# A change to a kernel

A Trainium2 kernel in raw Bass. Each change is traced through the code before it is run; then its result is given, and at the end why.

## The inputs

The reference program's inputs, by name, type and shape:

~~~text
L0_attn_x: float32 [4, 512, 256]
L0_attn_Wqkv: float32 [256, 768]
L0_attn_bqkv: float32 [768]
L0_attn_Wout: float32 [256, 256]
L0_attn_bout: float32 [256]
L0_ffn_gate_w: float32 [8, 256]
L0_ffn_gate_b: float32 [8]
L0_ffn_w1: float32 [8, 512, 256]
L0_ffn_b1: float32 [8, 512]
L0_ffn_w2: float32 [8, 256, 256]
L0_ffn_b2: float32 [8, 256]
L1_attn_Wq: float32 [256, 256]
L1_attn_bq: float32 [256]
L1_attn_Wk: float32 [128, 256]
L1_attn_bk: float32 [128]
L1_attn_Wv: float32 [128, 256]
L1_attn_bv: float32 [128]
L1_attn_Wo: float32 [256, 256]
L1_attn_bo: float32 [256]
L1_attn_rand_matrix: float32 [8, 16]
L1_ffn_W1: float32 [1024, 256]
L1_ffn_W2: float32 [256, 1024]
L1_ffn_W3: float32 [1024, 256]
~~~

## The kernel

This version passes the check below. Parts that the changes do not touch are left out, as marked.

~~~python
from contextlib import ExitStack
import numpy as np
import concourse.bass as bass
from concourse import mybir
ALU = mybir.AluOpType
ACT = mybir.ActivationFunctionType
F32 = mybir.dt.float32
F32R = mybir.dt.float32r
F16 = mybir.dt.float16
U32 = mybir.dt.uint32
I32 = mybir.dt.int32
AX_X = mybir.AxisListType.X
P = 128
BATCH, SEQ, D = 4, 512, 256
TOKENS = BATCH * SEQ
TILES = TOKENS // P
BATCH_P = P // BATCH
BT = SEQ // P
KC = D // P
EPS = 1e-5
E, I = 8, 256
# ... lines 22 to 24 left out
H, HD = 16, 16
# ... lines 26 to 30 left out
LIVE = (2 * TOKENS + E * (P - 1)) // P
PAIRS = -(-LIVE // 2)
# ... lines 33 to 35 left out
GATE_P = 32
# ... lines 37 to 40 left out
EARLY = E // 2 + 1
# ... lines 42 to 62 left out
class Norm:
# ... lines 64 to 69 left out
        self.rstd_done = s("rstd_done")
# ... lines 71 to 88 left out
    def stats_first(self, b, tiles, x_block):
        for i in tiles:
            self.nc.vector.bn_stats(self.g.bn6[:, self.slot(b), i, :], x_block(i))
    def stats_last(self, dve, b, tiles, x_block):
        nc, g, q = self.nc, self.g, self.slot(b)
        for i in tiles:
# ... lines 95 to 108 left out
    def normalise_tiles(self, b, tiles, x_block):
        nc, g, q = self.nc, self.g, self.slot(b)
        for i in tiles:
            last = nc.vector.tensor_scalar(self.xn()[:, q, i, :], x_block(i), g.bn2[:, q, i, 0:1],
                                           g.rstd[:, q, i:i + 1], ALU.subtract, ALU.mult)
        return last
    def rstd(self, pool, b):
# ... lines 116 to 120 left out
        nc.gpsimd.tensor_tensor(g.rstd[:, q, :], g.var_eps[:, q, :], g.neg_half[:, 0:BT], ALU.pow) \
            .then_inc(self.rstd_done, 1)
    def rstd_and_shift(self, pool, b, minus_mean, shift, shift_done):
# ... lines 124 to 129 left out
        nc.gpsimd.tensor_tensor(g.rstd[:, q, :], g.var_eps[:, q, :], g.neg_half[:, 0:BT], ALU.pow) \
            .then_inc(self.rstd_done, 1)
        pool.wait_ge(self.rstd_done, b + 1)
        nc.gpsimd.tensor_tensor(shift[:, q, :], minus_mean[:, q, :], g.rstd[:, q, :], ALU.mult) \
            .then_inc(shift_done, 1)
    def normalise_by_scalar(self, act, b, x_block, shift, shift_done):
        nc, g, q = self.nc, self.g, self.slot(b)
        act.wait_ge(shift_done, b + 1)
        for i in range(BT):
            last = nc.scalar.activation(self.xn()[:, q, i, :], x_block(i), ACT.Identity,
                                        bias=shift[:, q, i:i + 1], scale=g.rstd[:, q, i:i + 1])
        last.then_inc(self.xn_done, 1)
    def normalise(self, dve, b, x_block):
        nc, g, q = self.nc, self.g, self.slot(b)
        dve.wait_ge(self.rstd_done, b + 1)
        if not isinstance(b, int) or b >= self.slots:
            dve.wait_ge(self.turned, b - self.slots + 1)
        for i in range(BT):
            last = nc.vector.tensor_scalar(self.xn()[:, q, i, :], x_block(i), g.bn2[:, q, i, 0:1],
                                           g.rstd[:, q, i:i + 1], ALU.subtract, ALU.mult)
        last.then_inc(self.xn_done, 1)
    def turn(self, pe, b, banks, taken=None):
        nc, g, q = self.nc, self.g, self.slot(b)
        pe.wait_ge(self.xn_done, b + 1)
        if not isinstance(b, int) or b >= self.slots:
            pe.wait_ge(taken or self.lo_done, b - self.slots + 1)
        for k in range(KC):
            for i in range(BT):
                last = nc.tensor.transpose(g.ps[:, banks + k, i * P:(i + 1) * P],
                                           self.xn()[:, q, i, k * P:(k + 1) * P], g.ident[:, :])
        last.then_inc(self.turned, 1)
# ... lines 161 to 168 left out
class Choice:
    def __init__(self, nc, sem, g, norm, xt_of, banks):
        self.nc, self.g, self.norm, self.xt_of, self.banks = nc, g, norm, xt_of, banks
# ... lines 172 to 187 left out
    def choose(self, dve, b, bank):
        nc, g = self.nc, self.g
        mine = slice(b * BT, (b + 1) * BT)
        dve.wait_ge(self.logits_ready, b + 1)
        nc.vector.tensor_tensor(g.logits[:, mine, :],
                                g.ps[:, bank, 0:BT * E].rearrange("p (t e) -> p t e", e=E),
                                g.gate_b[:, :].unsqueeze(1).to_broadcast([P, BT, E]), ALU.add) \
            .then_inc(self.logits_added, 1)
        dve.wait_ge(self.logits_added, b + 1)
        for t in range(b * BT, (b + 1) * BT):
            last = nc.vector.max(g.top[:, t, :], g.logits[:, t, :])
        last.then_inc(self.top_done, 1)
        dve.wait_ge(self.top_done, b + 1)
        for t in range(b * BT, (b + 1) * BT):
            last = nc.vector.max_index(g.top_at[:, t, :], g.top[:, t, :], g.logits[:, t, :])
        last.then_inc(self.at_done, 1)
def program(nc, ins, out):
    with ExitStack() as ctx:
# ... lines 206 to 208 left out
        g.ps = ctx.enter_context(nc.psum_tensor("ps", [P, 8, 512], F32))
# ... lines 210 to 217 left out
        g.rstd = sb("rstd", [P, BATCH, BT])
# ... lines 219 to 229 left out
        g.gate_w = sb("gate_w", [P, KC, GATE_P])
        g.gate_b = sb("gate_b", [P, E])
        g.iota = sb("iota", [P, E])
        g.logits = sb("logits", [P, TILES, E])
        g.top = sb("top", [P, TILES, 8])
        g.top_at = sb("top_at", [P, TILES, 8], U32)
        g.low_dram = nc.dram_tensor("low_weights", (E // 2, P, REC_W1 + REC_W2), F32, kind="Internal").ap()
# ... lines 237 to 241 left out
        g.back = nc.alloc_sbuf_tensor_at("back", [P, BATCH, 2, BT, D], F32, offset=nc.sbuf_base + 2 * 3 * D * 4)
        g.back_here = [sem(f"back_here{b}") for b in range(BATCH)]
        g.back_half = sem("back_half")
        g.w_early = nc.alloc_sbuf_tensor_at("w_early", [P, E, REC_W1 + REC_W2], F32R,
                                            offset=nc.sbuf_base + E * (REC_W1 + REC_W2) * 4)
# ... lines 247 to 249 left out
        with ExitStack() as first:
            g.wqkv = upper(first, "wqkv", [P, KC, 3 * D])
            g.wout = upper(first, "wout", [P, KC, D])
# ... lines 253 to 256 left out
        ahead = lambda n, q, shape: nc.alloc_sbuf_tensor_at(f"{n}{q % 2}", shape, F32R, offset=nc.sbuf_top - (q + 1) * one)
# ... lines 258 to 261 left out
        f.xn = nc.alloc_sbuf_tensor_at("xn", [P, 2, BT, D], F32, offset=f.base)
        f.xt = [nc.alloc_sbuf_tensor_at(f"xt{q}", [P, 2, KC, SEQ], F32R, offset=f.base + (q + 1) * 8192) for q in range(2)]
        f.back = nc.alloc_sbuf_tensor_at("back1", [P, 3, 2, BT, D], F32, offset=f.base + 42 * 1024)
# ... lines 265 to 280 left out
        f.norm = Norm(nc, sem, g, "fea_norm", 2)
# ... lines 282 to 301 left out
class Region:
    def __init__(self, nc, ctx, name, size):
        self.nc, self.name = nc, name
        self.base = self.at = nc.sbuf_base
        self.end = self.base + size
        ctx.enter_context(nc.sbuf_tensor(name, [P, size // 4], F32))
    def __call__(self, name, shape, dt=F32):
        tensor = self.nc.alloc_sbuf_tensor_at(f"{self.name}_{name}", shape, dt, offset=self.at)
        self.at += -(-(2 if dt == F16 else 4) * int(np.prod(shape[1:])) // 32) * 32
        assert self.at <= self.end, (self.name, name, self.at - self.end)
        return tensor
    def again(self):
        self.at = self.base
def constants(nc, pool, g, done, gate_cleared):
    nc.gpsimd.memset(g.gate_w[:, :, :], 0.0).then_inc(gate_cleared, 1)
# ... lines 317 to 326 left out
    nc.gpsimd.iota(g.ahead[:, :], [[1, P]], base=0, channel_multiplier=-1, **exact).then_inc(done, 1)
    pool.wait_ge(done, 1)
    nc.gpsimd.tensor_scalar(g.strict[:, :], g.ahead[:, :], 0.0, None, ALU.is_gt)
    nc.gpsimd.tensor_scalar(g.minus_low[:, :], g.row[:, :], float(LO_ROW), -1.0, ALU.is_ge, ALU.mult).then_inc(done, 1)
    pool.wait_ge(done, 2)
    nc.gpsimd.tensor_scalar(g.row_e[:, :], g.minus_low[:, :], float(LO_ROW), None, ALU.mult).then_inc(done, 1)
    pool.wait_ge(done, 3)
    nc.gpsimd.tensor_tensor(g.row_e[:, :], g.row_e[:, :], g.row[:, :], ALU.add).then_inc(done, 1)
# ... lines 335 to 341 left out
        last = nc.vector.scalar_tensor_tensor(out=g.x[:, t, :], in0=f.back[:, b % 3, r, i, :],
                                              scalar=g.route[:, r, t:t + 1], in1=g.x[:, t, :],
                                              op0=ALU.mult, op1=ALU.add)
    last.then_inc(f.combined, 1)
def experts_stage(nc, g, ins, which, x_dram, f):
    with ExitStack() as ctx:
# ... lines 348 to 353 left out
        if which == 0:
# ... lines 355 to 357 left out
            offset = sb("offset", [P, TILES, E])
            free_yet = lambda name, at, shape: nc.alloc_sbuf_tensor_at(f"{tag}_{name}", shape, F16, offset=nc.sbuf_top + at)
# ... lines 360 to 363 left out
        top_atf = sb("top_atf", [P, TILES, 2])
# ... lines 365 to 368 left out
        pos = sb("pos", [P, 2, 2 * TILES])
# ... lines 370 to 379 left out
        AHEAD = 3
# ... lines 381 to 412 left out
        pick = narrow("pick", [P, 2, TILES, E])
# ... lines 414 to 416 left out
        spot = narrow("spot", [P, 2, TILES, E])
# ... lines 418 to 431 left out
        else:
            rec_here = g.early_here[0:E // 2] + [sem(f"rec_here{e}") for e in range(E // 2, E)]
            low_here = g.early_here[E // 2:] + [sem(f"low_here{e}") for e in range(EARLY, E)]
        if which == 0:
            low_stored = sem("low_stored")
        LOADED = E // 2 if which == 1 else 0
# ... lines 438 to 440 left out
        hi_split, lo_split, zeroed = sem("hi_split"), sem("lo_split"), sem("zeroed")
# ... lines 442 to 446 left out
        routed, margin_done, route_done, chosen_done = (
            sem("routed"), sem("margin_done"), sem("route_done"), sem("chosen_done"))
# ... lines 449 to 451 left out
        gathered = [sem(f"gathered{s}") for s in range(AHEAD)]
        scattered = [sem(f"scattered{s}") for s in range(2)]
        x_turned, xhi_done, xlo_done, h_ready = sem("x_turned"), sem("xhi_done"), sem("xlo_done"), sem("h_ready")
        sig_done, gate_done, y_done, y_turned = sem("sig_done"), sem("gate_done"), sem("y_done"), sem("y_turned")
        yhi_done, ylo_done, o_ready, out_done = sem("yhi_done"), sem("ylo_done"), sem("o_ready"), sem("out_done")
        if which == 0:
            norm = Norm(nc, sem, g, "norm", BATCH)
            gate_cleared, gate_here, sums_ps, sums_out, offset_done = (
                sem("gate_cleared"), sem("gate_here"), sem("sums_ps"), sem("sums_out"), sem("offset_done"))
            rows_turned, rows_copied, logits_done = norm.turned, norm.hi_done, norm.lo_done
            gate_ps, gate_out, gate_turned, chosen_by = sem("gate_ps"), sem("gate_out"), sem("gate_turned"), sem("chosen_by")
            xt_of = lambda b: xt[b // 2][:, b % 2, :, :]
        split = lambda t, name: [(t[0][:, k, :], t[1][:, k, :], ins[name][:, k, :]) for k in range(KC)]
        flat = lambda ap: ap.rearrange("p a n -> p (a n)")
        if which == 0:
            jobs = split(g.wqkv, "wqkv") + split(g.wout, "wout")
        else:
            jobs = [(flat(had_r[:, :, :]), later[:, 0:2 * P], flat(ins["had"]))]
            for at in (slice(0, HC // 2), slice(HC // 2, HC)):
                jobs.append((flat(part[0][:, at, :]), flat(part[1][:, at, :]), flat(ins["w2"][:, at, :])))
# ... lines 472 to 476 left out
        h_part = lambda j, half: g.ps[:, 2 * (j % 2):2 * (j % 2) + size(j), :].rearrange(
            "p i (c h f) -> p i c h f", c=IC, h=2)[:, :, :, half, :]
# ... lines 479 to 481 left out
        o_bank = lambda j: g.ps[:, 7 if j < PAIRS - 1 else 0, 0:size(j) * D]
# ... lines 483 to 486 left out
        def _(sp):
            if which == 0:
                for b in range(BATCH):
                    sp.dma_start(g.x[:, b * BT:(b + 1) * BT, :], x_dram[:, b * BT:(b + 1) * BT, :]) \
                        .then_inc(x_here[b], 16)
                    if b == 0:
                        sp.dma_start(g.ident[:, :], ins["ident"]).then_inc(consts, 16)
                        sp.wait_ge(gate_cleared, 1)
                        sp.dma_start(g.gate_w[:, :, 0:E], ins["gate_w"]).then_inc(gate_here, 16)
            def record(e):
                to = f32(w[1 if e < E - LOADED else 0][:, e, :])
                sp.dma_start(to, ins["moe"][e][:, 0:REC_W1 + REC_W2]).then_inc(rec_here[e], 16)
            def stored_low(e):
                sp.dma_start(f32(w[1][:, e, :]), g.low_dram[e - E // 2]).then_inc(low_here[e - E // 2], 16)
# ... lines 501 to 519 left out
            else:
                biases()
                for e in range(E - LOADED, E):
# ... lines 523 to 531 left out
            for j, (hi, _, source) in enumerate(jobs):
# ... lines 533 to 536 left out
                if which == 0 and j == len(jobs) - 1:
                    sp.wait_ge(lo_split, E)
# ... lines 539 to 541 left out
                if which == 1 and j == 1:
                    for b in range(BATCH):
                        mine = slice(b * BT, (b + 1) * BT)
                        sp.dma_start(g.x[:, mine, :], by_sixteens(g.turned_dram[0])[:, mine, :]).then_inc(x_here[b], 16)
            if which == 1:
                sp.dma_start(w3_raw[:, :, :], ins["w3"]).then_inc(w3_here, 16)
            for j in range(PAIRS - 2, PAIRS):
# ... lines 549 to 551 left out
            if which == 0:
                for half, here in ((0, g.back_half), (1, g.back_here[0])):
                    tiles = slice(2 * half, 2 * half + 2)
                    for r in range(2):
                        sp.dma_start(g.back[:, 0, r, tiles, :],
                                     by_tiles(g.made_dram[r * TOKENS:(r + 1) * TOKENS, :], 0)[:, tiles, :]).then_inc(here, 16)
            for b in range(BATCH if which == 1 else 0):
                if b >= 3:
                    sp.wait_ge(f.combined, 2 * (b - 2))
                for r in range(2):
                    rows = g.made_dram[r * TOKENS:(r + 1) * TOKENS, :]
                    mine = by_sixteens(rows)[:, b * BT:(b + 1) * BT, :]
                    sp.dma_start(f.back[:, b % 3, r, :, :], mine).then_inc(f.back_here[b % 3], 16)
        @block.gpsimd
        def _(pool):
            if which == 0:
                constants(nc, pool, g, pool_const, gate_cleared)
# ... lines 569 to 571 left out
            def offsets(b):
# ... lines 573 to 576 left out
                mine = offset[:, b * BT:(b + 1) * BT, :]
                nc.gpsimd.tensor_tensor(mine, gate_sums[:, :].unsqueeze(1).to_broadcast([P, BT, E]),
                                        shift[:, b, :].unsqueeze(2).to_broadcast([P, BT, E]), ALU.mult) \
                    .then_inc(offset_done, 1)
                pool.wait_ge(offset_done, 2 * b + 1)
                nc.gpsimd.tensor_tensor(mine, mine, g.gate_b[:, :].unsqueeze(1).to_broadcast([P, BT, E]), ALU.add) \
                    .then_inc(offset_done, 1)
# ... lines 584 to 597 left out
            at = lambda q, n: bass.IndirectOffsetOnAxis(ap=index[:, q, n:n + 1], axis=0)
            def gather(j):
                if j >= AHEAD:
                    pool.wait_ge(x_turned, j - AHEAD + 1)
                for i in range(size(j)):
                    nc.gpsimd.indirect_dma_start(out=xs[:, j % AHEAD, i, :], out_offset=None, in_=g.xn_dram[:, :],
                                                 in_offset=at(0, 2 * j + i)).then_inc(gathered[j % AHEAD], 16)
            def scatter(j):
                pool.wait_ge(out_done, j + 1)
                for i in range(size(j)):
                    nc.gpsimd.indirect_dma_start(out=g.made_dram[:, :], out_offset=at(1, 2 * j + i),
                                                 in_=made[:, j % 2, i, :], in_offset=None) \
                        .then_inc(scattered[j % 2], 16)
            for j in range(AHEAD):
                gather(j)
            for j in range(PAIRS + 2):
                if j + AHEAD < PAIRS:
                    gather(j + AHEAD)
                if j >= 2:
                    scatter(j - 2)
            if which == 1:
                f.first_norm.rstd(pool, 0)
        @block.tensor
        def _(pe):
# ... lines 622 to 626 left out
            if which == 0:
# ... lines 628 to 642 left out
                def gates(b):
# ... lines 644 to 646 left out
                    for k in range(KC):
                        last = nc.tensor.matmul(g.ps[k * GATE_P:(k + 1) * GATE_P, b, :], g.gate_w[:, k, :],
                                                xt_of(b)[:, k, :], start=True, stop=True)
                    last.then_inc(gate_ps, 1)
                def turn_gates(b):
                    pe.wait_ge(gate_out, b + 1)
                    for i in range(BT):
                        both = slice(0, KC * GATE_P)
                        last = nc.tensor.transpose(g.ps[:, b, i * KC * GATE_P:(i + 1) * KC * GATE_P],
                                                   by_gate[both, b % 2, i * P:(i + 1) * P], g.ident[both, both])
                    last.then_inc(gate_turned, 1)
# ... lines 658 to 703 left out
            def turn(j):
                pe.wait_ge(gathered[j % AHEAD], landed(j, AHEAD))
                for i in range(size(j)):
                    for k in range(KC):
                        last = nc.tensor.transpose(x_bank(j)[:, (i * KC + k) * P:(i * KC + k + 1) * P],
                                                   xs[:, j % AHEAD, i, k * P:(k + 1) * P], g.ident[:, :])
                last.then_inc(x_turned, 1)
            def low_half_of(n):
                pe.wait_ge(lo_split, due[n])
# ... lines 713 to 718 stand in the diff
                                     start=True, stop=False)
                    for k in range(KC):
# ... lines 721 to 728 stand in the diff
                last.then_inc(h_ready, 1)
            def first(j, mine=None, between=None):
                mine = mine or [expert(2 * j + i) for i in range(size(j))]
                pe.wait_ge(xlo_done, j + 1)
                if j >= 2:
                    pe.wait_ge(y_done, j - 1)
                for i in range(size(j)):
                    n = 2 * j + i
                    if i and between:
                        between()
                    nc.tensor.matmul(h_bank(j, i), owner_row[:, n:n + 1].to_broadcast([P, P]), b1_row[:, :],
                                     start=True, stop=False)
                    for k in range(KC):
                        weight = lambda q: w[q][:, bass.ds(mine[i], 1), k * 2 * I:(k + 1) * 2 * I]
                        for a, c in ((0, 0), (1, 0), (0, 1)):
                            last = nc.tensor.matmul(h_bank(j, i), xb[a][:, j % 2, i, k, :], weight(c),
                                                    start=False, stop=(k == KC - 1 and c == 1))
                last.then_inc(h_ready, 1)
                return mine
# ... lines 748 to 756 left out
            def second(j, mine=None):
                mine = mine or [expert(2 * j + i) for i in range(size(j))]
                pe.wait_ge(ylo_done, j + 1)
                if 0 < j < PAIRS - 1:
                    pe.wait_ge(out_done, j)
                for i in range(size(j)):
                    n = 2 * j + i
                    nc.tensor.matmul(o_bank(j)[:, i * D:(i + 1) * D], owner_row[:, n:n + 1].to_broadcast([P, P]),
                                     b2_row[:, :], start=(i == 0), stop=False, skip_group_check=True)
                    for c in range(IC):
                        weight = lambda q: w[q][:, bass.ds(mine[i], 1), REC_W1 + c * D:REC_W1 + (c + 1) * D]
# ... lines 768 to 770 left out
                last.then_inc(o_ready, 1)
            ahead_of = [expert(n) for n in range(2)]
            if which == 0:
                due = [nc.tensor.value_load(halves_due[0:1, n:n + 1], min_val=1, max_val=E) for n in range(4)]
# ... lines 775 to 791 stand in the diff
                        low_half_of(2)
                        low_half_of(3)
                    elif j == 2 and which == 0:
                        pe.wait_ge(lo_split, E)
                    kept.append(first(j, mine))
                if 1 <= j < PAIRS - 1:
                    turn(j + 1)
                if 1 <= j <= PAIRS:
                    turn_y(j - 1)
                if j >= PAIRS - 1:
                    second(j - 2, kept[j - 2 - PAIRS])
                elif j >= 2:
                    second(j - 2)
            if which == 1:
                pe.wait_ge(later_lo, len(jobs))
                pe.wait_ge(y_done, PAIRS)
                for o in range(HC):
                    if o == HC - 2:
                        pe.wait_ge(out_done, PAIRS)
# ... lines 811 to 818 left out
                f.first_norm.turn(pe, 0, 0)
        @block.scalar
        def _(act):
            def high(e):
                act.wait_ge(rec_here[e], 16)
                raw = w[1 if e < E - LOADED else 0]
                nc.scalar.activation(w[0][:, e, :], f32(raw[:, e, :]), ACT.Copy).then_inc(hi_split, 1)
# ... lines 826 to 830 left out
            def tables():
                if which == 0:
                    act.wait_ge(pool_const, 1)
                nc.scalar.activation(blocks_of[:, :, :], g.blocks[:, :].unsqueeze(2).to_broadcast([P, NB, 2 * TILES]),
                                     ACT.Copy)
                nc.scalar.activation(rows_of[:, :, :], g.column[:, :].unsqueeze(2).to_broadcast([P, P, TILES]),
# ... lines 837 to 847 left out
            def copy_gates(b):
                act.wait_ge(gate_ps, b + 1)
                if b >= 2:
                    act.wait_ge(gate_turned, b - 1)
                both = slice(0, KC * GATE_P)
# ... lines 853 to 911 left out
            for j in range(PAIRS + 2):
                if j + 1 < PAIRS:
                    high_x(j + 1)
                if j < PAIRS:
                    sigmoid(j)
                if 1 <= j <= PAIRS:
# ... lines 918 to 922 left out
            if which == 1:
                act.wait_ge(w3_here, 16)
                act.wait_ge(later_lo, len(jobs))
                act.wait_ge(y_done, PAIRS)
# ... lines 927 to 932 left out
        def _(dve):
# ... lines 934 to 937 left out
            def low_weights(e):
                dve.wait_ge(hi_split, e + 1)
                nc.vector.tensor_tensor(w[1][:, e, :], f32(w[1][:, e, :]), f32(w[0][:, e, :]), ALU.subtract) \
# ... lines 941 to 965 stand in the diff
                    nc.vector.tensor_tensor(equal, value, top[:, :, r:r + 1].to_broadcast(some), ALU.is_equal) \
                        .then_inc(chosen_by, 1)
                    dve.wait_ge(chosen_by, done + 2)
                    nc.vector.scalar_tensor_tensor(out=numbered, in0=equal, scalar=-float(E),
                                                   in1=g.iota[:, :].unsqueeze(1).to_broadcast(some),
                                                   op0=ALU.mult, op1=ALU.add).then_inc(chosen_by, 1)
# ... lines 972 to 994 stand in the diff
                                               in1=Y_BANK, op0=ALU.mult, op1=ALU.add).then_inc(b_row, 1)
                nc.vector.scalar_tensor_tensor(out=b2_row[:, :], in0=f32(b2_hi[:, :]), scalar=g.minus_low[:, :],
                                               in1=b2_src[:, :], op0=ALU.mult, op1=ALU.add).then_inc(b_row, 1)
            if which == 0:
                normalise_and_choose()
            if which == 1:
                nc.vector.tensor_tensor(margin[:, :], g.top[:, :, 1], g.top[:, :, 0], ALU.subtract).then_inc(margin_done, 1)
                nc.vector.tensor_copy(top_atf[:, :, :], g.top_at[:, :, 0:2]).then_inc(routed, 1)
                dve.wait_ge(routed, 1)
                for r in range(2):
                    last = nc.vector.tensor_tensor(pick[:, r, :, :], top_atf[:, :, r:r + 1].to_broadcast([P, TILES, E]),
                                                   g.iota[:, :].unsqueeze(1).to_broadcast([P, TILES, E]), ALU.is_equal)
                last.then_inc(routed, 1)
            dve.wait_ge(routed, 2)
            nc.vector.tensor_tensor(chosen[:, :, :], pick[:, 0, :, :], pick[:, 1, :, :], ALU.add) \
                .then_inc(chosen_done, 1)
            nc.vector.memset(count[:, 3, :], 1.0)
            if which == 0:
                nc.vector.tensor_tensor(margin[:, :], top_atf[:, :, 1], top_atf[:, :, 0], ALU.subtract) \
# ... lines 1014 to 1037 left out
            nc.vector.tensor_tensor(place[:, :, :], place[:, :, :], starts.unsqueeze(2).to_broadcast([P, E, TILES]),
                                    ALU.add).then_inc(routed, 1)
            dve.wait_ge(routed, 12)
            for r in range(2):
                last = nc.vector.tensor_tensor(spot[:, r, :, :], pick[:, r, :, :],
# ... lines 1043 to 1045 left out
            nc.vector.tensor_reduce(pos[:, 0, :], spot[:, :, :, :].rearrange("p r t e -> p (r t) e"), AX_X, ALU.add) \
                .then_inc(routed, 1)
            dve.wait_ge(routed, 14)
            nc.vector.tensor_scalar(pos[:, 1, :], pos[:, 0, :], -(P - 1) / 2, ROUND_P, ALU.add, ALU.add) \
                .then_inc(routed, 1)
            dve.wait_ge(routed, 15)
            nc.vector.tensor_scalar(pos_block[:, :], pos[:, 1, :], ROUND_P, None, ALU.subtract).then_inc(routed, 1)
            dve.wait_ge(routed, 16)
            nc.vector.tensor_tensor(pos_row[:, :], pos[:, 0, :], pos_block[:, :], ALU.subtract)
            dve.wait_ge(tables_done, 1)
            nc.vector.tensor_tensor(slot_is[:, :, :], blocks_of[:, :, :],
                                    pos_block[:, :].unsqueeze(1).to_broadcast([P, NB, 2 * TILES]), ALU.is_equal) \
                .then_inc(routed, 1)
            dve.wait_ge(routed, 17)
            nc.vector.tensor_tensor(slot_token[:, :, :], slot_is[:, :, :],
                                    g.token[:, :].unsqueeze(1).to_broadcast([P, NB, 2 * TILES]), ALU.mult)
            for r in range(2):
                mine = slice(r * TILES, (r + 1) * TILES)
# ... lines 1064 to 1070 stand in the diff
            slots = g.ps[:, 1, 0:NB]
            nc.vector.tensor_scalar(index_f[:, 0, :], slots, 0.0, float(TOKENS + 1), ALU.is_lt, ALU.mult)
            nc.vector.tensor_scalar(index_f[:, 6, :], slots, 0.0, float(REAL + 1), ALU.is_lt, ALU.mult)
            nc.vector.scalar_tensor_tensor(out=index_f[:, 1, :], in0=slots, scalar=0.0, in1=g.stand_in[:, :],
# ... lines 1075 to 1087 left out
            nc.vector.tensor_tensor(past[:, :, :], g.blocks[:, :].unsqueeze(2).to_broadcast([P, NB, E]),
                                    ends.unsqueeze(1).to_broadcast([P, NB, E]), ALU.is_ge).then_inc(routed, 1)
# ... lines 1090 to 1093 left out
            dve.wait_ge(routed, 23)
            nc.vector.tensor_copy(owner_i[:, :], owner[:, :])
            if which == 0:
                nc.vector.tensor_scalar(halves_due[:, :], owner[:, :], 1.0, None, ALU.add)
# ... lines 1098 to 1104 stand in the diff
                dve.wait_ge(xhi_done, j + 1)
                nc.vector.tensor_tensor(xb[1][:, j % 2, 0:size(j), :, :].rearrange("p i k s -> p (i k s)"), x_bank(j),
                                        f32(xb[0][:, j % 2, 0:size(j), :, :]).rearrange("p i k s -> p (i k s)"),
                                        ALU.subtract).then_inc(xlo_done, 1)
# ... lines 1109 to 1123 left out
                                        f32(yb[0][:, j % 2, 0:size(j), :, :]).rearrange("p i c s -> p (i c s)"),
                                        ALU.subtract).then_inc(ylo_done, 1)
            def low_later(j):
                dve.wait_ge(later_hi, j + 1)
# ... lines 1128 to 1140 stand in the diff
                    product(j)
                if 1 <= j <= PAIRS:
                    low_y(j - 1)
# ... lines 1144 to 1163 left out
def attention_stage(nc, g, ins):
    with ExitStack() as ctx:
# ... lines 1166 to 1215 left out
        norm = Norm(nc, sem, g, "norm", BATCH)
        after = Norm(nc, sem, g, "after", 2)
# ... lines 1218 to 1223 left out
        SHIFTED = ((0,), (1,), (2, 3))
# ... lines 1225 to 1237 left out
        def at_step(t, offset):
            return [m for m, (_, begin) in enumerate(AFTER) if begin is not None and t == begin + offset]
# ... lines 1240 to 1242 left out
        def _(sp):
# ... lines 1244 to 1258 left out
            def place_shift(w):
                sp.wait_ge(q_out, w + CARRY + 1)
                for a in range(2):
                    at = 64 * a + 3 * HD
                    sp.dma_start(f32(qt[at:at + 1, w % 4, :]), f32(qt[at + 1:at + 2, (w + CARRY) % 4, :])) \
# ... lines 1264 to 1288 left out
        def _(pool):
# ... lines 1290 to 1295 left out
            norm.rstd(pool, 0)
            pool.wait_ge(consts, CONSTS)
            def biased(b):
# ... lines 1299 to 1301 left out
                nc.gpsimd.tensor_tensor(rows, rows, bout[:, :].unsqueeze(1).to_broadcast([P, BT, D]), ALU.add) \
                    .then_inc(x_biased, 1)
            def swapped(n):
# ... lines 1305 to 1309 left out
                for s in range(2):
                    last = nc.gpsimd.tensor_tensor(
                        dst[:, :, s, :], src[:, :, 1 - s, :],
                        rope_s[:, n % BT, s * HALF:(s + 1) * HALF].unsqueeze(1).to_broadcast([P, 2 * H, HALF]),
                        ALU.mult)
                last.then_inc(b_done, 1)
            def low(n):
# ... lines 1317 to 1319 left out
                for s, (stack, hi, lo) in enumerate(((q_stack, 0, 1), (k_stack, 0, 2))):
# ... lines 1321 to 1334 left out
            norm.rstd(pool, 1)
            for t in range(ALL + LAG + 1):
# ... lines 1337 to 1340 left out
                if front < BATCH:
# ... lines 1342 to 1359 left out
                    elif u == 20 and b + 2 < BATCH:
                        norm.rstd(pool, b + 2)
                if t in RSTD_AT:
                    after.rstd(pool, RSTD_AT[t])
            after.rstd(pool, BATCH - 1)
        @block.tensor
        def _(pe):
# ... lines 1367 to 1386 left out
            def project_v(b, i, bank):
                for q, (k, a, c) in enumerate(STEPS_K):
# ... lines 1389 to 1391 left out
            def project_b_v():
                pe.wait_ge(bv_lo_done, 1)
                for q, (k, a, c) in enumerate(STEPS_K):
# ... lines 1395 to 1397 left out
            def turn_stack(w, stack, bank, done):
# ... lines 1399 to 1403 left out
                last.then_inc(done, 1)
# ... lines 1405 to 1416 left out
            def scores(t):
# ... lines 1418 to 1421 left out
                for a in range(2):
                    if t:
                        pe.wait_ge(max_done, 2 * t + a - 1)
                    at, col = slice(64 * a, 64 * a + 3 * HD), 0
                    for i in SCORES[step]:
                        n = (i + 1) * P
                        last = nc.tensor.matmul(g.ps[:, a, col:col + n], qt[at, w % 4, i * P:n], kt[at, w % 4, 0:n],
# ... lines 1429 to 1431 left out
            def shifted(t):
# ... lines 1433 to 1435 left out
                for a in range(2):
                    if t:
                        pe.wait_ge(exp_done, 2 * t + a - 1)
                    at, col = slice(64 * a, 64 * a + 3 * HD + 1), 0
                    for j in SHIFTED[step]:
                        n = SEQ - j * P
                        last = nc.tensor.matmul(g.ps[:, 2 + a, col:col + n], kt[at, w % 4, j * P:(j + 1) * P],
                                                qt[at, w % 4, j * P:SEQ], start=True, stop=True)
# ... lines 1444 to 1479 left out
            def project_half(b, half, bank):
                pe.wait_ge(clo_done, 2 * b + 2)
                steps = [(k, a, c) for k in range(KC) for a, c in ((0, 0), (0, 1), (1, 0))]
                for i in range(2):
                    t = 2 * half + i
                    for q, (k, a, c) in enumerate(steps):
# ... lines 1486 to 1488 left out
            def project_last(k, half, bank):
                pe.wait_ge(clo_done, 2 * LAST + k + 1)
                for i in range(2):
                    t = 2 * half + i
# ... lines 1493 to 1498 left out
            def turn_after(m):
# ... lines 1500 to 1505 left out
                after.turn(pe, m, bank_of(m), after.hi_done)
# ... lines 1507 to 1661 left out
        def _(act):
# ... lines 1663 to 1704 left out
            def exponentials(t):
                w, step = t // STEPS, t % STEPS
                n = sum(SEQ - j * P for j in SHIFTED[step])
                at = part(SHIFTED[step][0])
# ... lines 1709 to 1800 left out
        def _(dve):
            tiles = lambda b: (lambda i: g.x[:, b * BT + i, :])
            def normalise(b):
                dve.wait_ge(norm.rstd_done, b + 1)
# ... lines 1805 to 1810 left out
            def low_x(b, k, bank):
                dve.wait_ge(xhi_done, 2 * b + k + 1)
                nc.vector.tensor_tensor(xt[1][:, k, :], g.ps[:, bank, :], f32(xt[0][:, k, :]), ALU.subtract) \
                    .then_inc(xlo_done, 1)
# ... lines 1815 to 1856 left out
            def normalise_group(q, bank):
# ... lines 1858 to 1862 left out
                mine = inv_sum[:, q, :].rearrange("p (i c) -> p i c", i=BT)
                nc.vector.reciprocal(mine, sums[:, :, :, HD]).then_inc(inv_done, 1)
# ... lines 1865 to 1872 left out
            def add(b, half, bank):
                dve.wait_ge(x_biased, b + 1)
                dve.wait_ge(out_ps, 2 * b + half + 1)
# ... lines 1876 to 1885 left out
            def after_piece(m, piece):
# ... lines 1887 to 1892 left out
                elif piece == BT + 2:
                    dve.wait_ge(after.rstd_done, m + 1)
                    may_overwrite(m)
                    after.normalise_tiles(m, range(0, 2), tiles(m))
                elif piece == BT + 3:
                    after.normalise_tiles(m, range(2, BT), tiles(m)).then_inc(after.xn_done, 1)
# ... lines 1899 to 1901 left out
            def add_back(b, half):
# ... lines 1903 to 1906 left out
                for r in range(2):
                    if r:
                        dve.wait_ge(combined, 4 * b + 2 * half + 1)
# ... lines 1910 to 2028 left out
            for half in range(2):
                add(LAST, half, 2 + half)
                dve.wait_ge(x_added, 2 * LAST + half + 1)
# ... lines 2032 to 2035 left out
            dve.wait_ge(after.rstd_done, BATCH)
            may_overwrite(LAST)
            after.normalise_tiles(LAST, range(BT), tiles(LAST)).then_inc(after.xn_done, 1)
            choice.choose(dve, LAST, bank_of(LAST) + 1)
def hadamard_stage(nc, g, ins, which, out, stored, f):
    with ExitStack() as ctx:
# ... lines 2042 to 2060 left out
        norm = f.first_norm if which == 0 else f.next_norm
# ... lines 2062 to 2070 left out
        def _(sp):
# ... lines 2072 to 2089 left out
            if which == 1:
                rows = out.rearrange("b s d -> (b s) d")
                for m in range(BATCH):
                    sp.wait_ge(x_added, m + 1)
                    tiles = slice(m * BT, (m + 1) * BT)
# ... lines 2095 to 2125 left out
        def _(pe):
            def turn(b):
                if b >= 2:
                    pe.wait_ge(x_added, b - 1)
                norm.turn(pe, b, pair(b))
            def first(n):
                b, c = n // HC, n % HC
                if n >= 2:
                    pe.wait_ge(y_done, n - 1)
                if c == 0:
                    pe.wait_ge(norm.lo_done, b + 1)
                for half, w in enumerate((g.w1, g.w3)):
                    for k in range(KC):
                        for q, (a, low) in enumerate(((0, 0), (0, 1), (1, 0))):
                            last = nc.tensor.matmul(g.ps[:, bank(n, half), :], w[a][:, k, c * P:(c + 1) * P],
                                                    xt[low][:, b % 2, k, :], start=(k == 0 and q == 0),
                                                    stop=(k == KC - 1 and q == 2))
                last.then_inc(both_ps, 1)
            def second(n):
# ... lines 2145 to 2148 left out
                for i in range(BT):
                    o = g.ps[:, pair(b) + i // 2, (i % 2) * D:(i % 2 + 1) * D]
                    at = slice(i * P, (i + 1) * P)
# ... lines 2152 to 2280 left out
def features_stage(nc, g, ins, f):
# ... lines 2282 to 2291 left out
    with ExitStack() as ctx:
# ... lines 2293 to 2323 left out
        norm, next_norm = f.norm, f.next_norm
# ... lines 2325 to 2376 left out
        def _(pe):
# ... lines 2378 to 2386 left out
            def turn(gr):
                pe.wait_ge(tables_done, gr + 1)
                norm.turn(pe, gr, 0)
# ... lines 2390 to 2398 left out
            def tile(t):
                gr, i = t // BT, t % BT
                at = slice(i * P, (i + 1) * P)
# ... lines 2402 to 2436 left out
            for s in STEPS:
# ... lines 2438 to 2440 left out
                mine, piece = values_of(s)
# ... lines 2442 to 2484 left out
        def _(act):
# ... lines 2486 to 2514 left out
            def values(gr):
# ... lines 2516 to 2518 left out
                mine = v[:, BT * (gr % 2):BT * (gr % 2) + BT, :, :]
# ... lines 2520 to 2534 left out
            for s in STEPS:
# ... lines 2536 to 2549 left out
                mine, piece = values_of(s)
# ... lines 2551 to 2564 left out
        def _(dve):
# ... lines 2566 to 2610 left out
            def weigh(t):
# ... lines 2612 to 2615 left out
                nc.vector.tensor_tensor(
                    wv_prod[:, t % 2, :, :, :],
                    sums[:, t % 2, :, :].unsqueeze(3).to_broadcast([P, HKV, H, HD]),
                    v[:, t % 8, :, :].unsqueeze(2).to_broadcast([P, HKV, H, HD]), ALU.mult).then_inc(prod_done, 1)
# ... lines 2620 to 2711 left out
~~~

## The check

Each version is built for the chip and then run in the instruction-level simulator with its race detector on. The run must end, and the outputs must be finite and agree with the reference within bounds. A version can fail by a data race, a semaphore race, a deadlock, NaN or inf, wrong values, a read of memory that it has not written, or a refusal by the build. The simulator fills memory that was never written with NaN and refuses most reads of bytes that still belong to an earlier tile.

## Change 1, to the kernel above

~~~diff
--- before.py
+++ after.py
@@ -713,6 +713,9 @@
             def first_by_halves(mine, between):
                 pe.wait_ge(xlo_done, 1)
                 pe.wait_ge(hi_split, E)
+                if which == 1:
+                    for here in low_here:
+                        pe.wait_ge(here, 16)
                 weight = lambda i, q, k: w[q][:, bass.ds(mine[i], 1), k * 2 * I:(k + 1) * 2 * I]
                 for i in range(2):
                     nc.tensor.matmul(h_bank(0, i), owner_row[:, i:i + 1].to_broadcast([P, P]), b1_row[:, :],
@@ -721,8 +724,11 @@
                         for a in range(2):
                             nc.tensor.matmul(h_bank(0, i), xb[a][:, 0, i, k, :], weight(i, 0, k), start=False, stop=False)
                 between()
+                if which == 1:
+                    pe.wait_ge(lo_split, E - LOADED)
                 for i in range(2):
-                    low_half_of(i)
+                    if which == 0:
+                        low_half_of(i)
                     for k in range(KC):
                         last = nc.tensor.matmul(h_bank(0, i), xb[0][:, 0, i, k, :], weight(i, 1, k),
                                                 start=False, stop=(k == KC - 1))
@@ -775,17 +781,10 @@
             turn(0)
             pe.wait_ge(b_row, 2)
             spin(nc, g, 0, 6)
-            if which == 1:
-                pe.wait_ge(hi_split, E)
-                pe.wait_ge(lo_split, E - LOADED)
-                for here in low_here:
-                    pe.wait_ge(here, 16)
             kept = []
             for j in range(PAIRS + 2):
-                if j == 0 and which == 0:
+                if j == 0:
                     first_by_halves(ahead_of, lambda: turn(1))
-                elif j == 0:
-                    first(0, ahead_of, lambda: turn(1))
                 elif j < PAIRS:
                     mine = [expert(2 * j + i) for i in range(size(j))]
                     if j == 1 and which == 0:
@@ -941,25 +940,29 @@
                     .then_inc(lo_split, 1)
             def choose(b):
                 choice.choose(dve, b, b)
-            def logits(b):
-                dve.wait_ge(gate_turned, b + 1)
-                dve.wait_ge(offset_done, 2 * b + 2)
-                for k, other in enumerate((offset, g.logits)):
-                    if k:
-                        dve.wait_ge(logits_done, 2 * b + 1)
-                    for i in range(BT):
-                        t, at = b * BT + i, (i * KC + k) * GATE_P
-                        last = nc.vector.scalar_tensor_tensor(out=g.logits[:, t, :], in0=g.ps[:, b, at:at + E],
-                                                              scalar=g.rstd[:, b, i:i + 1], in1=other[:, t, :],
-                                                              op0=ALU.mult, op1=ALU.add)
-                    last.then_inc(logits_done, 1)
-            def choose_best(half):
-                mine = slice(half * TILES // 2, (half + 1) * TILES // 2)
-                some = [P, TILES // 2, E]
-                value, top, at = g.logits[:, mine, :], top_atf[:, mine, :], pos[:, 0, mine]
-                equal, numbered = spot[:, 0, mine, :], spot[:, 1, mine, :]
-                dve.wait_ge(logits_done, 4 * half + 4)
-                done = 10 * half
+            def logits(half):
+                dve.wait_ge(gate_turned, 2 * half + 2)
+                mine = slice(2 * half, 2 * half + 2)
+                tiles = slice(2 * half * BT, (2 * half + 2) * BT)
+                part_of = lambda k: g.ps[:, mine, 0:BT * KC * GATE_P].rearrange(
+                    "p b (t k e) -> p b t k e", t=BT, k=KC)[:, :, :, k, 0:E]
+                value = g.logits[:, tiles, :].rearrange("p (b t) e -> p b t e", b=2)
+                terms = spot[:, 0, tiles, :].rearrange("p (b t) e -> p b t e", b=2)
+                by = g.rstd[:, mine, :].unsqueeze(3).to_broadcast([P, 2, BT, E])
+                nc.vector.tensor_tensor(value, part_of(0), by, ALU.mult)
+                nc.vector.tensor_tensor(terms, part_of(1), by, ALU.mult).then_inc(logits_done, 1)
+                dve.wait_ge(logits_done, 3 * half + 1)
+                nc.vector.tensor_tensor(value, value, terms, ALU.add).then_inc(logits_done, 1)
+                dve.wait_ge(offset_done, 4 * half + 4)
+                dve.wait_ge(logits_done, 3 * half + 2)
+                nc.vector.tensor_tensor(g.logits[:, tiles, :], g.logits[:, tiles, :], offset[:, tiles, :], ALU.add) \
+                    .then_inc(logits_done, 1)
+            def choose_best():
+                some = [P, TILES, E]
+                value, top, at = g.logits[:, :, :], top_atf[:, :, :], pos[:, 0, 0:TILES]
+                equal, numbered = spot[:, 0, :, :], spot[:, 1, :, :]
+                dve.wait_ge(logits_done, 6)
+                done = 0
                 for r in range(2):
                     nc.vector.tensor_reduce(top[:, :, r], value, AX_X, ALU.max).then_inc(chosen_by, 1)
                     dve.wait_ge(chosen_by, done + 1)
@@ -972,23 +975,22 @@
                     dve.wait_ge(chosen_by, done + 3)
                     nc.vector.tensor_reduce(at, numbered, AX_X, ALU.min).then_inc(chosen_by, 1)
                     dve.wait_ge(chosen_by, done + 4)
-                    last = nc.vector.tensor_tensor(pick[:, r, mine, :], numbered, at.unsqueeze(2).to_broadcast(some),
+                    last = nc.vector.tensor_tensor(pick[:, r, :, :], numbered, at.unsqueeze(2).to_broadcast(some),
                                                    ALU.is_equal)
                     if r == 0:
                         last.then_inc(chosen_by, 1)
                         dve.wait_ge(chosen_by, done + 5)
-                        nc.vector.scalar_tensor_tensor(out=value, in0=pick[:, 0, mine, :], scalar=-1e30,
+                        nc.vector.scalar_tensor_tensor(out=value, in0=pick[:, 0, :, :], scalar=-1e30,
                                                        in1=value, op0=ALU.mult, op1=ALU.add).then_inc(chosen_by, 1)
                         done += 6
                         dve.wait_ge(chosen_by, done)
-                last.then_inc(routed, 1)
+                last.then_inc(routed, 2)
             def normalise_and_choose():
                 for b in range(BATCH):
                     stats(b)
                 for half in range(2):
-                    logits(2 * half)
-                    logits(2 * half + 1)
-                    choose_best(half)
+                    logits(half)
+                choose_best()
             def bias_rows():
                 dve.wait_ge(b_hi, 2)
                 nc.vector.scalar_tensor_tensor(out=b1_row[:, :], in0=f32(b1_hi[:, :]), scalar=g.minus_low[:, :],
@@ -1064,7 +1066,7 @@
                 nc.vector.tensor_tensor(slot_row[:, r, :, :], rows_of[:, :, :],
                                         pos_row[:, mine].unsqueeze(1).to_broadcast([P, P, TILES]), ALU.is_equal) \
                     .then_inc(spread, 1)
-            GAP = 2 if which == 0 else 1
+            GAP = 1
             for e in range(GAP):
                 low_weights(e)
             dve.wait_ge(tokens_ps, 1)
@@ -1098,7 +1100,7 @@
             nc.vector.tensor_scalar(owner_row[:, :], owner[:, :], g.row_e[:, :], None, ALU.is_equal) \
                 .then_inc(owner_done, 1)
             bias_rows()
-            BEFORE = GAP if which == 0 else E - LOADED
+            BEFORE = GAP if which == 0 else E - LOADED - 1
             for e in range(GAP, BEFORE):
                 low_weights(e)
             def low_x(j):
@@ -1128,13 +1130,20 @@
                 hi, lo, _ = jobs[j]
                 nc.vector.tensor_tensor(lo, later[:, 0:hi.shape[1]], f32(hi), ALU.subtract).then_inc(later_lo, 1)
             if which == 0:
-                for e in range(GAP, GAP + 3):
+                dve.wait_ge(gathered[0], 16)
+                for e in (GAP, GAP + 1):
                     low_weights(e)
-            low_x(0)
-            for e in range(BEFORE + (3 if which == 0 else 0), E - LOADED):
-                low_weights(e)
+                low_x(0)
+                for e in (GAP + 2, GAP + 3):
+                    low_weights(e)
+                low_x(1)
+                for e in range(GAP + 4, E):
+                    low_weights(e)
+            else:
+                low_x(0)
+                low_weights(E - LOADED - 1)
             for j in range(PAIRS + 2):
-                if j + 1 < PAIRS:
+                if j + 1 < PAIRS and (j or which == 1):
                     low_x(j + 1)
                 if j < PAIRS:
                     gate(j)
~~~

### Trace

1. Hunks in order.
 - `first_by_halves`: gains `low_here` waits and `lo_split >= E - LOADED` for `which == 1`; `low_half_of(i)` only for `which == 0`.
 - Tensor prologue: waits on `hi_split`, `lo_split`, `low_here` leave; j == 0 always takes `first_by_halves`.
 - `logits`: now per half; two PSUM products by `g.rstd`, a sum through `spot[:, 0]`, then `offset` added; `logits_done` is 3 per half.
 - `choose_best`: once, over all 16 tiles; `chosen_by` restarts at 0; `routed` raised by 2.
 - `GAP` is 1; `BEFORE` for stage 1 is 3.
 - DVE tail: new wait on `gathered[0]`, weights interleaved with `low_x(0)` and `low_x(1)`, the loop skips its j = 0 `low_x` for stage 0.

2. Stage 1 on the tensor queue. Do the moved waits still precede the reads? `xlo_done >= 1`, `hi_split >= 8` and every `low_here >= 16` come before `weight(i, 0, k)`; `lo_split >= 4` comes before `weight(i, 1, k)`. `low_here` has `early_here[4:]` plus three more. `due`, built only for stage 0, is reached only under `which == 0`. DVE gives `low_weights(0)`, then 1 and 2 in `range(1, 3)`, then `low_x(0)`, then `low_weights(3)`: four increments. The tensor engine meets `xlo_done` without the fourth, and DVE needs nothing from it in between. This closes.

3. Stage 0 weight order: 0; then 1, 2; `low_x(0)`; 3, 4; `low_x(1)`; 5, 6, 7. That is eight increments in ascending e, so `due[n]`, owner + 1, keeps its meaning. Is `low_x(1)` a cycle? It waits `xhi_done >= 2`, from `high_x(1)` in the first trip of the scalar loop, which needs `turn(1)`. `turn(1)` is `between()`, ahead of `low_half_of(0)`, and needs only `xlo_done >= 1`, `hi_split >= 8` and the gather. So the tensor engine can then stand at `lo_split >= 8` while DVE passes `low_x(1)` and gives the rest. In the loop, j = 0 does not call `low_x(1)` again; j = 1 calls `low_x(2)`. No cycle.

4. `logits` shapes. `part_of(k)` takes banks 2*half and 2*half+1, columns 0:256, split as t = 4, k = 2, e = 32, with e cut to 8: [P, 2, 4, 8]. `value`, `terms` and `by` match. Three free dims on `tensor_tensor` are also in `wv_prod`, so the form is accepted. Each product has one PSUM input, the limit the Trainium skill states for VectorE. `gate_turned >= 2*half + 2` covers both banks.

5. Is `spot` wide enough for `terms`? `narrow` is not shown, but `spot` later carries positions up to thousands, which reduce into `pos` and must be exact; fp16 would lose them above 2048. Four-byte storage is the consistent reading, so no finding. `spot[:, 0]` is rewritten as `equal` only after `logits_done >= 6`, by which time the adds have read it.

6. Counts. Half 0 gives 1, 2, 3 and half 1 gives 4, 5, 6; waits are 3*half+1, 3*half+2, then 6. `offset_done >= 4*half + 4` equals 2b + 2 for b = 2*half + 1. `chosen_by` runs 1 to 6, then 7 to 10. `routed` reaches 2 at the last `pick`, which `dve.wait_ge(routed, 2)` needs. Any left-out waiter on the old totals of `logits_done` (8) or `chosen_by` (20) cannot be checked.

7. Who orders the read of `g.rstd`? The pool writes it with `ALU.pow` and increments `rstd_done`. Previously `dve.wait_ge(offset_done, 2 * b + 2)` preceded the read, and `offset_done` follows `shift`, made from `rstd`. Now `tensor_tensor(value, part_of(0), by, ALU.mult)` follows only `gate_turned`; the `offset_done` wait comes two instructions later. The algebra, `rstd` times product plus `gate_sums * shift`, says the gates run on unnormalised rows, so their data does not need `rstd`. An order could remain if, for one, the scalar queue runs `normalise_by_scalar(b)`, which waits `shift_done`, before `copy_gates(b)`. That order is in left-out lines. This is a possible data race, not proved.

8. The new `dve.wait_ge(gathered[0], 16)`. `gather(0)` runs `for i in range(size(j))`, each DMA with `.then_inc(gathered[j % AHEAD], 16)`. LIVE is 5112 // 128 = 39 and PAIRS is 20, so `size(0)` is 2: two indirect DMAs, total 32, with no wait between them. Can the value 16 be met in different ways? The Trainium skill's DMA page says the semaphore collects +1 writes from 16 engines that finish independently, and that two DMAs in flight sharing one semaphore can fill each other's count. So 16 may be DMA 0 whole, or a part of each. The other wait, `landed(j, AHEAD)` in `turn`, is the one that guards the data.

9. Does the absence of a data read close step 8? DVE reads no `xs` after that wait, so the data is safe; the wait only paces the weights. The semaphore still has a wait at a value inside a group of two unordered increments, which a semaphore-race check concerns regardless of what follows. Nothing before the wait orders DMA 1 after it: the pool issues both back to back. The other printed DMA waits use a semaphore with one DMA, or their groups' wait values are not shown. The suspicion stands on printed lines.

10. Is there also a later refill? `gather(3)` raises `gathered[0]` again after `x_turned >= 1`, which is past `turn(0)` and its full-count wait; it adds nothing decisive. The DVE wait cannot hang, since the first gathers need nothing of DVE but what it issues earlier, such as the inputs of the index tables.

11. Weighing. Stage 1 reordering, weight counts, shapes and PSUM operands close. Two points stay open. The early `rstd` read would come sooner, but depends on unseen scalar order. The wait for 16 on a semaphore shared by two in-flight gathers is visible on every schedule. The forecast is a semaphore race at `gathered[0]`, with the `rstd` data race as the main alternative.

Verdict before the run: it fails with a semaphore race (chance of passing: 24 in 100).

### Result

The version failed with a data race.

~~~text
RaceCondition: Single-core race (core 0)
READ(rstd) without proper synchronization with prior op WRITE(rstd) which is Pool instruction #25, but this READ is only synchronized with Pool instructions through #16.
Prior Instruction I-169 :  PL TensorTensor wait:S[moe0_norm_eps_done]>=1 out=[dt.float32@rstd_set:[[16, 128], [1, 4]]] in=[dt.float32@var_eps_set:[[16, 128], [1, 4]], dt.float32@neg_half_set:[[64, 128], [1, 4]]] op=AluOpType.pow  update:S[moe0_norm_rstd_done]++1
Current Instruction I-3874 : DVE TensorTensor wait:S[moe0_gate_turned]>=2 out=[dt.float32@logits_set:[[128, 128], [1, 64]]] in=[dt.float32@ps_set:[[4096, 128], [512, 2], [64, 4], [1, 8]], dt.float32@rstd_set:[[16, 128], [1, 8], [0, 8]]] op=AluOpType.mult 
~~~

## Trying a fix

Step 7 found this: at half 0 the DVE multiply holds only `gate_turned` >= 2, reaching Pool #16, while Pool #25 writes `rstd`. A wait on `rstd_done` must precede both products; it leaves `offset_done` late. Step 8's partial wait on `gathered[0]` is mended too, to 32.

~~~diff
--- before.py
+++ after.py
@@ -943,4 +943,5 @@
             def logits(half):
                 dve.wait_ge(gate_turned, 2 * half + 2)
+                dve.wait_ge(norm.rstd_done, 2 * half + 2)
                 mine = slice(2 * half, 2 * half + 2)
                 tiles = slice(2 * half * BT, (2 * half + 2) * BT)
@@ -1131,5 +1132,5 @@
                 nc.vector.tensor_tensor(lo, later[:, 0:hi.shape[1]], f32(hi), ALU.subtract).then_inc(later_lo, 1)
             if which == 0:
-                dve.wait_ge(gathered[0], 16)
+                dve.wait_ge(gathered[0], 32)
                 for e in (GAP, GAP + 1):
                     low_weights(e)
~~~

Each batch raises `rstd_done` once, so 2 and 4 cover the batches that `by` reads, and the pool needs nothing from these products. `size(0)` is 2, so 32 counts both gathers; `gather(3)` raises the semaphore only after `x_turned`, hence after those increments. Neither wait closes a cycle on printed lines. The remaining risk is a left-out user of `logits_done` or of the space behind `spot`, which the first fault may hide. Chance of passing: 70 in 100.

The patched version passed the check.

The run confirms the two waits together; it was not run on a chip. The `rstd_done` wait cures the reported race and keeps `offset_done` late. No run tested the 32 alone or showed 16 failing; it gives up pacing on the first gather's count. "Each batch raises `rstd_done` once" guesses at left-out callers, "the pool needs nothing from these products" at left-out pool lines, and "hence after those increments" at `landed`, whose value is left out. No other place to mend shows.

## Why change 1 failed

The deciding rule comes from a skill page: engines run in parallel and order each other only through semaphores. The Trainium skill's architecture overview calls unsynced access to one memory a real hazard, so a chip could read stale `rstd`; no run on a chip shows it.

Before the change, `dve.wait_ge(offset_done, 2 * b + 2)` stood ahead of each such read and carried `rstd` with it, because the offsets use `shift`, and `rstd_and_shift` makes that after `pool.wait_ge(self.rstd_done, b + 1)`.

The trace in hindsight. Step 11 went wrong, not step 7. Step 7 found the pair, and step 11 then set it behind the gather because it "depends on unseen scalar order", though it also said the read "would come sooner".

What was assumed is that an unprinted scalar order might replace a removed wait. The printed old `logits` places `offset_done` ahead of its first read of `g.rstd`, and step 7's own algebra shows that the gate data needs no `rstd`; both favoured the race.

Steps 8 and 9 remain a sound doubt about `dve.wait_ge(gathered[0], 16)`, with two DMAs adding 16 each, but no run reached a verdict on it.

To carry over. When a change moves a wait below a computation, list every buffer that the wait ordered through the producer's chain, here `rstd` behind `offset_done`, and for each one used ahead of the wait's new place find an order, direct or through other waits, that holds before that use.
